# A change to a kernel

A Trainium2 kernel in Tile. Each change is traced through the code before it is run; then its result is given, and at the end why.

## The reference

~~~python
import numpy as np
import jax
import jax.numpy as jnp
def _softmax(x, axis=-1):
    return jax.nn.softmax(x, axis=axis)
def _gelu(x):
    return jax.nn.gelu(x, approximate=True)
def _silu(x):
    return jax.nn.silu(x)
def _sigmoid(x):
    return jax.nn.sigmoid(x)
def _layernorm(x, axis=-1, eps=1e-05):
    m = jnp.mean(x, axis=axis, keepdims=True)
    v = jnp.var(x, axis=axis, keepdims=True)
    return (x - m) / jnp.sqrt(v + eps)
def _scatter_add(tgt, idx, src, axis=0):
    return tgt.at[idx].add(src)
def _segment_sum(src, seg, n):
    return jax.ops.segment_sum(src, seg, n)
kernel_name = 'mk_cond_resid_d1_seqx_r2_f87d8e'
def setup_inputs(seed: int=0):
    np.random.seed(seed)
    _w = jnp.asarray
    def _rec_inputs():
        import jax
        import jax.numpy as jnp
        _rk = jax.random.key(seed)
        x = -7.109e-05 + 0.9999 * jax.random.normal(jax.random.fold_in(_rk, 1), (128, 128, 1024), jnp.float32)
        _lenS = 128 - jax.random.randint(jax.random.fold_in(_rk, 7), (128,), 0, max(1, 128 // 4) + 1, jnp.int32)
        _lenS2 = 128 - jax.random.randint(jax.random.fold_in(_rk, 8), (128,), 0, max(1, 128 // 4) + 1, jnp.int32)
        itok_B_0_7 = jax.random.randint(jax.random.fold_in(_rk, 11), (128,), 0, 8, jnp.int32)
        return (x, itok_B_0_7)
    x, itok_B_0_7 = _rec_inputs()
    def _L0_cond_setup():
        import jax, jax.numpy as jnp
        import numpy as np
        B, C, D, T, N_SUBJECTS = (128, 128, 128, 1024, 8)
        key = jax.random.key(seed)
        kx, ks, kw = jax.random.split(key, 3)
        x = jax.random.normal(kx, (B, C, T), dtype=jnp.float32)
        subjects = jax.random.randint(ks, (B,), 0, N_SUBJECTS, dtype=jnp.int64)
        weights = jax.random.normal(kw, (N_SUBJECTS, C, D), dtype=jnp.float32) * (1.0 / C ** 0.5)
        return {'x': x, 'subjects': subjects, 'weights': weights}
    _L0_cond_all = _L0_cond_setup()
    _L0_cond_in = {k: v for k, v in _L0_cond_all.items() if k in ('weights',)}
    del _L0_cond_all
    return {'x': x, 'itok_B_0_7': itok_B_0_7, 'L0_cond_weights': _L0_cond_in['weights']}
def reference(x, itok_B_0_7, L0_cond_weights):
    import jax
    import jax.numpy as jnp
    def _L0_cond_ref(x, subjects, weights):
        import jax, jax.numpy as jnp
        import numpy as np
        B, C, D, T, N_SUBJECTS = (128, 128, 128, 1024, 8)
        w = weights[subjects]
        out = jnp.einsum('bct,bcd->bdt', x, w)
        return out
    x = x + _L0_cond_ref(x, itok_B_0_7, L0_cond_weights)
    return x
_drawn_inputs = setup_inputs
def setup_inputs(seed=0):
    import zlib
    import numpy as np
    out = dict(_drawn_inputs(seed))
    spreads = {}
    factors = {}
    for name, (base, spread) in spreads.items():
        noise = np.random.default_rng([zlib.crc32(name.encode()), seed]).standard_normal(out[name].shape)
        drawn = base * np.exp(spread * noise) if base else spread * noise
        out[name] = jnp.asarray(drawn.astype(out[name].dtype))
    for name, factor in factors.items():
        out[name] = (out[name] * factor).astype(out[name].dtype)
    return out
~~~

## The kernel

This version passes the check below.

~~~python
from contextlib import ExitStack
import concourse.bass as bass
import concourse.tile as tile
from concourse import mybir
from concourse._compat import with_exitstack
F32 = mybir.dt.float32
I32 = mybir.dt.int32
ALU = mybir.AluOpType
H = 2
P = 2
R = 2
N = 512
IN = 4
OUT = 8
BEHIND = 3
EARLY = 8
LAST = 8
PAIR = 2
WHOLE = 12
DMA = 16
IDLE = 8
ROWS = 4
ALIGN = 4096
QUEUES = {mybir.EngineType.SP: "qSPDynamicHW", mybir.EngineType.Activation: "qActDynamicHW"}
def transfer(nc, engine, out, in_):
    later, nc._always_lower_symbolic_ap = nc._always_lower_symbolic_ap, False
    ins, outs = engine.lower_ap_dma(in_), engine.lower_ap_dma(out)
    nc._always_lower_symbolic_ap = later
    return engine.add_instruction(
        mybir.InstDMACopy(
            name=nc.get_next_instruction_name(),
            engine=engine.engine,
            ins=ins,
            outs=outs,
            mode="Copy",
            cce_op=ALU.bypass,
            queue=QUEUES[engine.engine],
        )
    )
@with_exitstack
def kernel_body(
    ctx: ExitStack,
    tc: tile.TileContext,
    x: bass.AP,
    subjects: bass.AP,
    weights: bass.AP,
    out: bass.AP,
):
    nc = tc.nc
    B, C, T = x.shape
    S, _, D = weights.shape
    A = C // R
    Q = P * H
    NT = B // Q
    SIZE = R * T
    BANKS = SIZE // N
    def sbuf(name, *shape, dtype=F32):
        return ctx.enter_context(nc.sbuf_tensor(name, list(shape), dtype)).ap()
    same = sbuf("same", C, 1, R * D)
    index = sbuf("index", 1, B + 2 * Q, dtype=I32)
    ws = [[sbuf(f"w{u}{p}", C, 1, R * D) for p in range(P)] for u in range(1)]
    room = -(nc.sbuf_base + -nc.sbuf_base % 32) % ALIGN
    if room:
        sbuf("room", C, room // 4)
    x_in = sbuf("x_in", C, IN * P * SIZE)
    x_out = sbuf("x_out", C, OUT * P * SIZE)
    w_all = sbuf("w_all", C, S, R * D)
    ws += [[sbuf(f"w{u}{p}", C, 1, R * D) for p in range(P)] for u in range(1, 2)]
    w_raw = x_out[:A, (OUT * P - 1) * SIZE :]
    zeros = x_out[:, (OUT * P - 2) * SIZE : (OUT * P - 2) * SIZE + N]
    given, near, wrap = (
        x_out[:1, (OUT * P - 3) * SIZE + k * B : (OUT * P - 3) * SIZE + (k + 1) * B].bitcast(I32)
        for k in range(3)
    )
    ps = [
        ctx.enter_context(nc.psum_tensor(f"ps{p}", [C, BANKS, N], F32)).ap() for p in range(P)
    ]
    s_given = tc.alloc_semaphore("s_given")
    s_wall = tc.alloc_semaphore("s_wall")
    s_index = tc.alloc_semaphore("s_index")
    s_zeros = tc.alloc_semaphore("s_zeros")
    s_same = tc.alloc_semaphore("s_same")
    s_sort = tc.alloc_semaphore("s_sort")
    s_product = tc.alloc_semaphore("s_product")
    s_eaten = tc.alloc_semaphore("s_eaten")
    s_added = tc.alloc_semaphore("s_added")
    s_ready = tc.alloc_semaphore("s_ready")
    s_free = tc.alloc_semaphore("s_free")
    s_go = tc.alloc_semaphore("s_go")
    s_room = tc.alloc_semaphore("s_room")
    s_in = [tc.alloc_semaphore(f"s_in{k}") for k in range(IN)]
    s_out = [tc.alloc_semaphore(f"s_out{k}") for k in range(OUT)]
    stores = [(i, 1) for i in range(NT - WHOLE)]
    stores += [(i, PAIR) for i in range(NT - WHOLE, NT, PAIR)]
    stored, counts = {}, [0] * OUT
    for i, n in stores:
        counts[i % OUT] += DMA
        stored[i] = (n, counts[i % OUT])
    def load(i, p):
        at = (i % IN * P + p) * SIZE
        transfer(
            nc,
            nc.scalar,
            x_in[:, at : at + SIZE].rearrange("c (o f) -> c o f", o=1),
            x[i * Q : (i + 1) * Q].rearrange("(h p) (b r) t -> p h b (r t)", p=P, r=ROWS)[p],
        ).then_inc(s_in[i % IN], DMA)
    def store(i, n):
        at = i % OUT * P * SIZE
        return transfer(
            nc,
            nc.sync,
            out[i * Q : (i + n) * Q].rearrange("(g h) (a r) t -> (h a) g (r t)", h=H, r=R),
            x_out[:, at : at + n * P * SIZE].rearrange("a (o f) -> a o f", o=1),
        )
    def subjects_of(at):
        _, subject = nc.values_load_multi_w_load_instructions(
            index[0:1, at],
            engines=[mybir.EngineType.DVE],
            min_val=0,
            max_val=S - 1,
            skip_runtime_bounds_check_because="the index is clamped on the chip above",
        )
        return subject
    def place(u, subject):
        return [
            nc.vector.tensor_tensor(
                ws[u][p][h * A : (h + 1) * A],
                w_all[h * A : (h + 1) * A, bass.ds(subject[h * P + p], 1), :],
                same[h * A : (h + 1) * A],
                ALU.add,
            )
            for p in range(P)
            for h in range(H)
        ]
    def multiply(i):
        nc.tensor.wait_ge(s_go, 1).then_inc(s_go, -1)
        nc.tensor.wait_ge(s_ready, 1).then_inc(s_ready, -1)
        for b in range(BANKS):
            if b % 2 == 0:
                nc.tensor.wait_ge(s_free, 1).then_inc(s_free, -1)
            e, t = divmod(b * N, T)
            for r in range(R):
                for p in range(P):
                    for h in range(H):
                        rows = slice(h * A, (h + 1) * A)
                        at = (i % IN * P + p) * SIZE + r * T + t
                        mm = nc.tensor.matmul(
                            ps[h][p * A : (p + 1) * A, b],
                            ws[i % 2][p][rows, 0, r * D + e * A : r * D + (e + 1) * A],
                            x_in[rows, at : at + N],
                            start=r == 0,
                            stop=r == R - 1,
                        )
            if b % 2 == 1:
                mm.then_inc(s_product, 1)
    def copy(slot, p, half):
        at = slot * (P * SIZE) + (p * SIZE + half * T)
        return nc.vector.tensor_copy(
            x_out[:, bass.ds(at, T)],
            ps[p][:, half * (T // N) : (half + 1) * (T // N)].rearrange("d b n -> d (b n)"),
        )
    def sort(h):
        nc.vector.tensor_copy(
            w_all[h * A : (h + 1) * A].rearrange("c s (r e a) -> c (s r) e a", r=R, e=R),
            w_raw.rearrange("c (g a e) -> c g e a", a=D // R, e=R),
        ).then_inc(s_sort, 1)
    with tc.tile_critical():
        transfer(
            nc,
            nc.scalar,
            w_raw.rearrange("a (s f) -> a s f", s=S),
            weights.rearrange("s (a r) d -> a s (r d)", r=R),
        ).then_inc(s_wall, DMA)
        nc.sync.dma_start(given, subjects.rearrange("(o b) -> o b", o=1)).then_inc(s_given, DMA)
        nc.vector.memset(zeros, 0.0).then_inc(s_zeros, 1)
        nc.tensor.wait_ge(s_zeros, 1)
        for _ in range(IDLE):
            nc.tensor.matmul(ps[P - 1][:, BANKS - 1], zeros[:, :D], zeros, start=True, stop=True)
        nc.vector.memset(index[:, B:], 0).then_inc(s_index, 1)
        nc.gpsimd.wait_ge(s_zeros, 1)
        for h in range(H):
            if h:
                nc.gpsimd.wait_ge(s_same, h)
            nc.gpsimd.affine_select(
                same[:, 0, :],
                same[:, 0, :] if h else zeros[:, : R * D],
                [[2 * C, R], [-2 * C, R], [-1, A]],
                ALU.not_equal,
                1.0,
                base=-h * A,
                channel_multiplier=1,
            ).then_inc(s_same, 1)
        for i in range(NT):
            if i >= IN:
                nc.scalar.wait_ge(s_eaten, i - IN + 1)
            for p in range(P):
                load(i, p)
        nc.vector.wait_ge(s_given, DMA)
        nc.vector.tensor_scalar(near, given, -S, S - 1, ALU.max, ALU.min).then_inc(s_index, 1)
        nc.vector.wait_ge(s_index, 2)
        nc.vector.tensor_scalar(wrap, near, 0, S, ALU.is_lt, ALU.mult).then_inc(s_index, 1)
        nc.vector.wait_ge(s_index, 3)
        nc.vector.tensor_tensor(index[:, :B], near, wrap, ALU.add).then_inc(s_index, 1)
        nc.gpsimd.wait_ge(s_zeros, 1).then_inc(s_room, OUT)
        for i in range(NT):
            if i - OUT in stored:
                n, count = stored[i - OUT]
                nc.gpsimd.wait_ge(s_out[i % OUT], count).then_inc(s_room, n)
            nc.gpsimd.wait_ge(s_in[i % IN], DMA * P * (i // IN + 1)).then_inc(s_ready, 1)
        for i, n in stores[:-1]:
            nc.sync.wait_ge(s_added, i + n + (BEHIND if EARLY <= i < NT - LAST else 0))
            store(i, n).then_inc(s_out[i % OUT], DMA)
        nc.vector.wait_ge(s_index, 4)
        subject = subjects_of(slice(0, 2 * Q))
        nc.vector.wait_ge(s_wall, DMA)
        for h in range(H):
            sort(h)
        nc.vector.wait_ge(s_sort, H)
        nc.vector.wait_ge(s_same, H)
        for u in range(2):
            placed = place(u, subject[u * Q : (u + 1) * Q])
            placed[0].then_inc(s_free, 1)
            placed[-1].then_inc(s_go, 1)
        with nc.vector.Fori(0, NT // 2) as turn:
            for u in range(2):
                subject = subjects_of(bass.ds(turn * (2 * Q) + (u + 2) * Q, Q))
                slot = (turn * 2 + u) % OUT
                nc.vector.wait_ge(s_room, 1).then_inc(s_room, -1)
                for half in range(2):
                    nc.vector.wait_ge(s_product, 1).then_inc(s_product, -1)
                    for p in range(P):
                        copied = copy(slot, p, half)
                        if half and not p:
                            copied.then_inc(s_eaten, 1)
                    copied.then_inc(s_free, 1)
                placed = place(u, subject)
                placed[0].then_inc(s_added, 1)
                placed[-1].then_inc(s_go, 1)
        with nc.tensor.Fori(0, NT // IN):
            for i in range(IN):
                multiply(i)
    with tc.tile_critical() as waits:
        for i, n in stores[:-1]:
            if i >= NT - OUT:
                nc.scalar.wait_ge(s_out[i % OUT], stored[i][1])
    last = store(*stores[-1])
    tc.add_manual_dep(
        last.ins,
        waits.name,
        mybir.DependencyInfo(mybir.DependencyClass.NoSync, mybir.DependencyReason.SCHED_ONLY),
        reason="the end of the program waits for it",
    )
_INS = ["x", "itok_B_0_7", "L0_cond_weights"]
_OUTS = [((128, 128, 1024), "float32")]
def kernel(**inputs):
    import numpy as _np
    import concourse.bacc as _bacc
    import concourse.tile as _tile
    from concourse import mybir as _mybir
    from concourse.bass_utils import run_bass_kernel_spmd as _run
    nc = _bacc.Bacc("TRN2", target_bir_lowering=False, num_devices=1)
    arrays, args = {}, []
    for name in _INS:
        a = _np.ascontiguousarray(inputs[name])
        arrays[f"in_{name}_dram"] = a
        args.append(nc.dram_tensor(f"in_{name}_dram", a.shape, _mybir.dt.from_np(a.dtype), kind="ExternalInput").ap())
    for i, (shape, dtype) in enumerate(_OUTS):
        dt = _mybir.dt.from_np(_np.dtype(dtype))
        args.append(nc.dram_tensor(f"out_{i}_dram", shape, dt, kind="ExternalOutput").ap())
    with _tile.TileContext(nc) as tc:
        kernel_body(tc, *args)
    r = _run(nc, [arrays], core_ids=[0])
    return r.results[0]["out_0_dram"]
~~~

## The check

Each version is built for the chip and then run in the instruction-level simulator with its race detector on. The run must end, and the outputs must be finite and agree with the reference within bounds. A version can fail by a data race, a semaphore race, a deadlock, NaN or inf, wrong values, a read of memory that it has not written, or a refusal by the build. The simulator fills memory that was never written with NaN and refuses most reads of bytes that still belong to an earlier tile. Tile gives a tile its slot at its first write; tiles of one tag take their slots in the order in which the code first writes them, while other ready work may be reordered; a deadlock over slots is found when the kernel is built.

## Change 1, to the kernel above

~~~diff
--- before.py
+++ after.py
@@ -12,14 +12,11 @@
 N = 512
 IN = 4
 OUT = 8
-BEHIND = 3
-EARLY = 8
-LAST = 8
 PAIR = 2
 WHOLE = 12
 DMA = 16
-IDLE = 8
-ROWS = 4
+IDLE = 6
+ROWS = 8
 ALIGN = 4096
 QUEUES = {mybir.EngineType.SP: "qSPDynamicHW", mybir.EngineType.Activation: "qActDynamicHW"}
 def transfer(nc, engine, out, in_):
@@ -57,6 +54,7 @@
     def sbuf(name, *shape, dtype=F32):
         return ctx.enter_context(nc.sbuf_tensor(name, list(shape), dtype)).ap()
     same = sbuf("same", C, 1, R * D)
+    mark = sbuf("mark", 1, OUT)
     index = sbuf("index", 1, B + 2 * Q, dtype=I32)
     ws = [[sbuf(f"w{u}{p}", C, 1, R * D) for p in range(P)] for u in range(1)]
     room = -(nc.sbuf_base + -nc.sbuf_base % 32) % ALIGN
@@ -66,7 +64,8 @@
     x_out = sbuf("x_out", C, OUT * P * SIZE)
     w_all = sbuf("w_all", C, S, R * D)
     ws += [[sbuf(f"w{u}{p}", C, 1, R * D) for p in range(P)] for u in range(1, 2)]
-    w_raw = x_out[:A, (OUT * P - 1) * SIZE :]
+    w_raw = x_out[:, (OUT * P - 1) * SIZE : (OUT * P - 1) * SIZE + S * D]
+    pick = x_out[:, (OUT * P - 1) * SIZE + S * D :].rearrange("c (r p) -> c r p", p=C)[:, :R]
     zeros = x_out[:, (OUT * P - 2) * SIZE : (OUT * P - 2) * SIZE + N]
     given, near, wrap = (
         x_out[:1, (OUT * P - 3) * SIZE + k * B : (OUT * P - 3) * SIZE + (k + 1) * B].bitcast(I32)
@@ -80,14 +79,16 @@
     s_index = tc.alloc_semaphore("s_index")
     s_zeros = tc.alloc_semaphore("s_zeros")
     s_same = tc.alloc_semaphore("s_same")
+    s_pick = tc.alloc_semaphore("s_pick")
+    s_picked = tc.alloc_semaphore("s_picked")
     s_sort = tc.alloc_semaphore("s_sort")
-    s_product = tc.alloc_semaphore("s_product")
+    s_ready = tc.alloc_semaphore("s_ready")
+    s_go = tc.alloc_semaphore("s_go")
     s_eaten = tc.alloc_semaphore("s_eaten")
-    s_added = tc.alloc_semaphore("s_added")
-    s_ready = tc.alloc_semaphore("s_ready")
-    s_free = tc.alloc_semaphore("s_free")
-    s_go = tc.alloc_semaphore("s_go")
-    s_room = tc.alloc_semaphore("s_room")
+    s_product, s_added, s_free, s_room = (
+        [tc.alloc_semaphore(f"s_{name}{p}") for p in range(P)]
+        for name in ("product", "added", "free", "room")
+    )
     s_in = [tc.alloc_semaphore(f"s_in{k}") for k in range(IN)]
     s_out = [tc.alloc_semaphore(f"s_out{k}") for k in range(OUT)]
     stores = [(i, 1) for i in range(NT - WHOLE)]
@@ -96,14 +97,17 @@
     for i, n in stores:
         counts[i % OUT] += DMA
         stored[i] = (n, counts[i % OUT])
-    def load(i, p):
-        at = (i % IN * P + p) * SIZE
+    def load(k, p, turn=None):
+        at = (k % IN * P + p) * SIZE
+        first = k * Q + p * H
+        if turn is not None:
+            first = turn * (IN * Q) + first
         transfer(
             nc,
             nc.scalar,
-            x_in[:, at : at + SIZE].rearrange("c (o f) -> c o f", o=1),
-            x[i * Q : (i + 1) * Q].rearrange("(h p) (b r) t -> p h b (r t)", p=P, r=ROWS)[p],
-        ).then_inc(s_in[i % IN], DMA)
+            x_in[:, at : at + SIZE],
+            x[bass.ds(first, H)].rearrange("h (b r) t -> (h b) (r t)", r=ROWS),
+        ).then_inc(s_in[k % IN], DMA)
     def store(i, n):
         at = i % OUT * P * SIZE
         return transfer(
@@ -125,7 +129,7 @@
         return [
             nc.vector.tensor_tensor(
                 ws[u][p][h * A : (h + 1) * A],
-                w_all[h * A : (h + 1) * A, bass.ds(subject[h * P + p], 1), :],
+                w_all[h * A : (h + 1) * A, bass.ds(subject[p * H + h], 1), :],
                 same[h * A : (h + 1) * A],
                 ALU.add,
             )
@@ -136,40 +140,61 @@
         nc.tensor.wait_ge(s_go, 1).then_inc(s_go, -1)
         nc.tensor.wait_ge(s_ready, 1).then_inc(s_ready, -1)
         for b in range(BANKS):
-            if b % 2 == 0:
-                nc.tensor.wait_ge(s_free, 1).then_inc(s_free, -1)
-            e, t = divmod(b * N, T)
+            if b < BANKS // 2:
+                for p in range(P):
+                    nc.tensor.wait_ge(s_free[p], 1 + p).then_inc(s_free[p], -1 - p)
             for r in range(R):
-                for p in range(P):
+                for p in reversed(range(P)):
                     for h in range(H):
+                        bank = b * 2 % BANKS + (b * 2 // BANKS + h) % 2
+                        e, t = divmod(bank * N, T)
                         rows = slice(h * A, (h + 1) * A)
+                        cols = slice((h ^ p) * A, ((h ^ p) + 1) * A)
                         at = (i % IN * P + p) * SIZE + r * T + t
                         mm = nc.tensor.matmul(
-                            ps[h][p * A : (p + 1) * A, b],
+                            ps[p][cols, bank],
                             ws[i % 2][p][rows, 0, r * D + e * A : r * D + (e + 1) * A],
                             x_in[rows, at : at + N],
                             start=r == 0,
                             stop=r == R - 1,
                         )
-            if b % 2 == 1:
-                mm.then_inc(s_product, 1)
-    def copy(slot, p, half):
-        at = slot * (P * SIZE) + (p * SIZE + half * T)
+                        if r == R - 1 and b >= BANKS // 2:
+                            mm.then_inc(s_product[p], 1)
+    def half_of(slot, half):
+        at = slot * (P * SIZE) + half * T
+        banks = slice(half * (T // N), (half + 1) * (T // N))
+        return at, banks
+    def copy(slot, half):
+        at, banks = half_of(slot, half)
         return nc.vector.tensor_copy(
-            x_out[:, bass.ds(at, T)],
-            ps[p][:, half * (T // N) : (half + 1) * (T // N)].rearrange("d b n -> d (b n)"),
-        )
-    def sort(h):
-        nc.vector.tensor_copy(
-            w_all[h * A : (h + 1) * A].rearrange("c s (r e a) -> c (s r) e a", r=R, e=R),
-            w_raw.rearrange("c (g a e) -> c g e a", a=D // R, e=R),
+            x_out[:, bass.ds(at, T)], ps[0][:, banks].rearrange("d b n -> d (b n)")
+        )
+    def swap(slot, half, h):
+        at, banks = half_of(slot, half)
+        return nc.scalar.copy(
+            x_out[h * A : (h + 1) * A, bass.ds(at + SIZE, T)],
+            ps[1][(1 - h) * A : (2 - h) * A, banks].rearrange("d b n -> d (b n)"),
+        )
+    def sort(engine, r):
+        engine(
+            w_all.rearrange("c s (r e a) -> c r s e a", r=R, e=R)[:, r],
+            ps[0][:, r * R : (r + 1) * R].rearrange("c g (s a e) -> c (g s) e a", a=A, e=R),
         ).then_inc(s_sort, 1)
+    def take(i):
+        slot = i % OUT if isinstance(i, int) else i
+        nc.scalar.wait_ge(s_room[1], 1).then_inc(s_room[1], -1)
+        for half in range(2):
+            nc.scalar.wait_ge(s_product[1], H).then_inc(s_product[1], -H)
+            for h in range(H):
+                swap(slot, half, h).then_inc(s_free[1], 1)
+        nc.scalar.copy(mark[:, bass.ds(slot, 1)], same[:1, 0, :1]).then_inc(s_added[1], 1)
     with tc.tile_critical():
+        load(0, 0)
         transfer(
             nc,
             nc.scalar,
-            w_raw.rearrange("a (s f) -> a s f", s=S),
-            weights.rearrange("s (a r) d -> a s (r d)", r=R),
+            w_raw.rearrange("c (s d) -> c s d", s=S),
+            weights.rearrange("s c d -> c s d"),
         ).then_inc(s_wall, DMA)
         nc.sync.dma_start(given, subjects.rearrange("(o b) -> o b", o=1)).then_inc(s_given, DMA)
         nc.vector.memset(zeros, 0.0).then_inc(s_zeros, 1)
@@ -178,6 +203,15 @@
             nc.tensor.matmul(ps[P - 1][:, BANKS - 1], zeros[:, :D], zeros, start=True, stop=True)
         nc.vector.memset(index[:, B:], 0).then_inc(s_index, 1)
         nc.gpsimd.wait_ge(s_zeros, 1)
+        nc.gpsimd.affine_select(
+            pick.rearrange("c r (h b) -> c r h b", h=H),
+            zeros[:, : R * C].rearrange("c (r h b) -> c r h b", r=R, h=H),
+            [[-1, R], [0, H], [-R, A]],
+            ALU.not_equal,
+            1.0,
+            base=0,
+            channel_multiplier=1,
+        ).then_inc(s_pick, 1)
         for h in range(H):
             if h:
                 nc.gpsimd.wait_ge(s_same, h)
@@ -190,51 +224,71 @@
                 base=-h * A,
                 channel_multiplier=1,
             ).then_inc(s_same, 1)
-        for i in range(NT):
-            if i >= IN:
-                nc.scalar.wait_ge(s_eaten, i - IN + 1)
+        for p in range(P):
+            nc.gpsimd.wait_ge(s_same, H).then_inc(s_room[p], OUT)
+        for k in range(IN):
             for p in range(P):
-                load(i, p)
+                if (k, p) != (0, 0):
+                    load(k, p)
+        nc.tensor.wait_ge(s_pick, 1)
+        nc.tensor.wait_ge(s_wall, DMA)
+        for r in range(R):
+            for g in range(S * D // N):
+                nc.tensor.matmul(
+                    ps[0][:, r * R + g],
+                    pick[:, r],
+                    w_raw[:, g * N : (g + 1) * N],
+                    start=True,
+                    stop=True,
+                ).then_inc(s_picked, 1)
+        nc.scalar.wait_ge(s_picked, S * D // N * R)
+        sort(nc.scalar.copy, 1)
+        with nc.scalar.Fori(0, NT // IN - 1) as turn:
+            for k in range(IN):
+                take((turn * IN + k) % OUT)
+                nc.scalar.wait_ge(s_eaten, 1).then_inc(s_eaten, -1)
+                for p in range(P):
+                    load(IN + k, p, turn)
+        for i in range(NT - IN, NT):
+            take(i)
         nc.vector.wait_ge(s_given, DMA)
         nc.vector.tensor_scalar(near, given, -S, S - 1, ALU.max, ALU.min).then_inc(s_index, 1)
         nc.vector.wait_ge(s_index, 2)
         nc.vector.tensor_scalar(wrap, near, 0, S, ALU.is_lt, ALU.mult).then_inc(s_index, 1)
         nc.vector.wait_ge(s_index, 3)
         nc.vector.tensor_tensor(index[:, :B], near, wrap, ALU.add).then_inc(s_index, 1)
-        nc.gpsimd.wait_ge(s_zeros, 1).then_inc(s_room, OUT)
         for i in range(NT):
             if i - OUT in stored:
                 n, count = stored[i - OUT]
-                nc.gpsimd.wait_ge(s_out[i % OUT], count).then_inc(s_room, n)
+                for p in range(P):
+                    nc.gpsimd.wait_ge(s_out[i % OUT], count).then_inc(s_room[p], n)
             nc.gpsimd.wait_ge(s_in[i % IN], DMA * P * (i // IN + 1)).then_inc(s_ready, 1)
         for i, n in stores[:-1]:
-            nc.sync.wait_ge(s_added, i + n + (BEHIND if EARLY <= i < NT - LAST else 0))
+            for p in range(P):
+                nc.sync.wait_ge(s_added[p], i + n)
             store(i, n).then_inc(s_out[i % OUT], DMA)
         nc.vector.wait_ge(s_index, 4)
         subject = subjects_of(slice(0, 2 * Q))
-        nc.vector.wait_ge(s_wall, DMA)
-        for h in range(H):
-            sort(h)
-        nc.vector.wait_ge(s_sort, H)
+        nc.vector.wait_ge(s_picked, S * D // N * R)
+        sort(nc.vector.tensor_copy, 0)
+        nc.vector.wait_ge(s_sort, R)
         nc.vector.wait_ge(s_same, H)
         for u in range(2):
             placed = place(u, subject[u * Q : (u + 1) * Q])
-            placed[0].then_inc(s_free, 1)
+            placed[0].then_inc(s_free[0], 1)
+            placed[1].then_inc(s_free[1], 2)
             placed[-1].then_inc(s_go, 1)
         with nc.vector.Fori(0, NT // 2) as turn:
             for u in range(2):
                 subject = subjects_of(bass.ds(turn * (2 * Q) + (u + 2) * Q, Q))
                 slot = (turn * 2 + u) % OUT
-                nc.vector.wait_ge(s_room, 1).then_inc(s_room, -1)
+                nc.vector.wait_ge(s_room[0], 1).then_inc(s_room[0], -1)
                 for half in range(2):
-                    nc.vector.wait_ge(s_product, 1).then_inc(s_product, -1)
-                    for p in range(P):
-                        copied = copy(slot, p, half)
-                        if half and not p:
-                            copied.then_inc(s_eaten, 1)
-                    copied.then_inc(s_free, 1)
+                    nc.vector.wait_ge(s_product[0], H).then_inc(s_product[0], -H)
+                    copied = copy(slot, half).then_inc(s_free[0], 1)
                 placed = place(u, subject)
-                placed[0].then_inc(s_added, 1)
+                placed[0].then_inc(s_added[0], 1)
+                placed[1].then_inc(s_eaten, 1)
                 placed[-1].then_inc(s_go, 1)
         with nc.tensor.Fori(0, NT // IN):
             for i in range(IN):
~~~

### Trace

1. Hunks in order.
   - Constants: BEHIND, EARLY and LAST go; IDLE 8→6; ROWS 4→8.
   - A new SBUF `mark` [1, 8].
   - `w_raw` becomes 128 partitions × 1024 floats, and `pick` takes the next 1024 floats (first 256 used).
   - New semaphores s_pick and s_picked. product, added, free and room become one per p.
   - `load` takes pairs of adjacent batches and an optional loop index.
   - `place` indexes `subject[p * H + h]`.
   - `multiply` gets new banks and columns. `copy` serves ps[0] on VectorE, and `swap` serves ps[1] on ScalarE.
   - `sort` reads PSUM. `take` is a ScalarE loop body. The prologue gains a selection matmul.
   - s_eaten is now decremented.

2. Space. `same` 1024 B, `mark` padded to 32, `index` 544 and two ws tiles at 2048 give 3648 B above the base, where 3616 stood. `room` rounds up to 4096. If the base is aligned, the later tensors do not move: 4 + 64 + 128 + 8 + 2 = 206 KiB, below about 208. The base itself is not printed.

3. Is the weight permutation right? The select value is c − r − 2b, so `pick[c, r, h*64+b]` is 1 exactly at c = 2b + r. The matmul puts weights[s, 2b+r, d] into partition h*64+b, bank 2r+g, with s = 4g + s'. `sort` reads `(s a e)` with a=64, e=2 and writes `(e a)` at w_all's r part, so column e*64+a is d = 2a+e. The old layout was the same, now on both partition halves. Bounds: 15*2048+1024 up to 16*2048 is 1024 floats, so `(r p)` gives 8 groups, of which two are used.

4. Who writes those bytes first? PE waits `s_pick` 1 and `s_wall` 16. Four matmuls raise s_picked to 4, and S*D//N*R = 4. ScalarE reads banks 2,3 of ps[0] and VectorE banks 0,1, so no bank is shared. VectorE waits `s_sort` 2 before `place`, so the ScalarE half of w_all is finished. `placed[0]` releases s_free[0] only after that, which protects ps[0].

5. Load layout. The source `(h b) (r t)` is 32 × 8192 and contiguous; the destination is 128 × 2048. Flat order gives partition h*64+a channels 2a and 2a+1 of batch first+h. Counts agree at 262144. A 32 KiB source run against an 8 KiB destination run is a mismatch of shape only, and partitions come from dim 0. Batch is i*4 + 2p + h, matching `subject[p * H + h]`.

6. Multiply banks by hand. b=0: h0→0, h1→1. b=1: h0→2, h1→3. b=2: h0→1, h1→0. b=3: h0→3, h1→2. Every bank gets both halves of its columns, h^p. Do two row tiles meet in one bank? Within one b they use different banks of each ps[p]; a bank returns only two b later, in its other column half. The Trainium skill's PSUM page warns of such a collision in one bank × quadrant, and the arrangement avoids it: the two row tiles of a bank write different column halves, so different quadrants. `start` at b=2 clears only `has_written` bits, not data, so the finished other half survives.

7. Output position. e = bank*512 // 1024 equals the half, so the channel is 2m+e. ps[0] holds batch h at half h. ps[1] holds it at half 1−h, and `swap` reads `(1 - h) * A` into `h * A`. The store expects batch 2g+h at partition half h, piece g; these agree. ScalarE reading at start 64 and writing at start 0 is quadrant aligned; the Trainium skill states no bar to it.

8. Free counts. Start: s_free[0] = 2, s_free[1] = 4. Tile 0 takes 1 and 2 at b=0, then 1 and 2 at b=1. VectorE gives 1 per half; the two swaps give 2 per half. Can ScalarE's increments meet tile 0's waits in place of VectorE's? A swap needs s_product[1] ≥ 2, raised at b=2 after both waits took all four. So the producers are ordered.

9. Product counts. At b=2 each p gets two increments, again at b=3, and each consumer takes two per half. Since p runs 1 then 0, the last matmul of a tile raises s_product[0]. `The Trainium skill`'s TensorE page says matmuls complete in program order, so VectorE's second wait covers all reads of ws and x_in, p=1 included. Then `place` may overwrite ws[u], and `placed[1]` may raise s_eaten.

10. ScalarE loop: turn 0..6, k 0..3. Turn 0, k 0: take tile 0, wait s_eaten, load tile 4 at batch 16 into slot 0. Turn 3, k 2: take 14, load 18. Turn 6, k 3: take 27, load 31 at first = 28+96 = 124, with p=1 at 126..127. Takes 28..31 follow. s_eaten gets 32 and loses 28; the leftover gates nothing. s_in[k] reaches 32 per round, and the next round starts only after that tile is consumed.

11. Stores and room. SP waits s_added[0] and s_added[1] ≥ i+n. s_added[1] rides on the `mark` copy after the swaps; ScalarE is strict FIFO, so the swaps precede it. `mark` reads `same`: written by GpSimd, and s_room[1] is raised only after `wait_ge(s_same, H)`, which closes that read. Tile 8 needs the ninth room unit, given after s_out[0] ≥ 16. Pair store 20 gives 2 at i=28, covering 29.

12. Scratch reuse. given lies in slot 6 p=1, zeros in slot 7 p=0, w_raw and pick in slot 7 p=1. Tile 6 and 7 writers need products that follow s_go, hence s_index 4, s_same 2 and the selection matmuls on PE.

13. Could it stall? ScalarE issues eight loads and the weights without waiting on compute, then s_picked. GpSimd runs pick, same and room, then waits for tile 0. VectorE places after s_sort. At i=8 GpSimd waits for store 0, which needs only tile 0. No cycle appears. The final store still follows the first critical block, whose exit waits are not printed.

14. Weighing. No fault was found. The riskiest new access is ScalarE's read of ps[1] beside PE writes, closed by `nc.scalar.wait_ge(s_product[1], H)` and the s_free[1] counts. Remaining doubt sits on the builder's handling of the register-addressed load in `transfer`, and on the shifted-partition copy. The forecast is a pass.

Verdict before the run: it passes the check (chance of passing: 83 in 100).

### Result

The version passed the check. It also gave the right result on a Trainium2 chip.

## Why change 1 passed

A near version read memory that it had not written, or went out of bounds:

~~~text
RuntimeError: Attempt to read data for sbuf tensor mark (id: 7) accessed memory that's uninitialized
~~~

From that version to this one:

~~~diff
--- before.py
+++ after.py
@@ -55,5 +55,5 @@
         return ctx.enter_context(nc.sbuf_tensor(name, list(shape), dtype)).ap()
     same = sbuf("same", C, 1, R * D)
-    mark = sbuf("mark", 1, 1)
+    mark = sbuf("mark", 1, OUT)
     index = sbuf("index", 1, B + 2 * Q, dtype=I32)
     ws = [[sbuf(f"w{u}{p}", C, 1, R * D) for p in range(P)] for u in range(1)]
@@ -188,5 +188,5 @@
             for h in range(H):
                 swap(slot, half, h).then_inc(s_free[1], 1)
-        nc.scalar.copy(mark, mark).then_inc(s_added[1], 1)
+        nc.scalar.copy(mark[:, bass.ds(slot, 1)], same[:1, 0, :1]).then_inc(s_added[1], 1)
     with tc.tile_critical():
         load(0, 0)
~~~

The place that could most easily break is the completion marker of ScalarE. Its semaphore `s_added[1]` rides on an extra copy after the swaps.

The near version wrote `nc.scalar.copy(mark, mark)` with `mark` of one element. Nothing printed writes `mark` before that copy reads it. The message names exactly this tensor: "sbuf tensor mark (id: 7) accessed memory that's uninitialized". The deciding rule, that a read of unwritten SBUF is refused, comes from the check's text and the message.

This version reads `same[:1, 0, :1]` instead. GpSimd writes that element, and `nc.gpsimd.wait_ge(s_same, H).then_inc(s_room[p], OUT)` comes before any `take` can pass `nc.scalar.wait_ge(s_room[1], 1)`. So the source is written and ordered, and `mark` is only written.

The width `OUT` gives each slot its own element. An element is written again eight tiles later, after another unit of `s_room[1]`. That unit follows the earlier tile's store, which waited on `s_added[1]`. A one-element `mark` with `same` as its source is not run.

The trace in hindsight. The forecast was right. A clause is false and decided nothing: step 3 says that the weight layout is "now on both partition halves", but the old `sort(h)`, called for each `h`, already wrote both halves of `w_all`; what is new is that `w_raw` spans all 128 partitions and a matmul does the duplication. Step 11 decided it: it asks who writes `same` and closes the read with `wait_ge(s_same, H)`, the near version's fault. It did not ask why `mark` has `OUT` elements. Its "ScalarE is strict FIFO, so the swaps precede it" takes completion order from queue order. The pass shows the detector accepts it, and the chip result was right. Step 14's doubts about the register-addressed load and the shifted-partition copy are settled by the pass and the correct chip result. Step 2 left the base unprinted and step 13 the exit waits; the build shows that the tensors fit, though not where the base lies, and the run ended.

To carry over. When a change adds a small copy only to carry a semaphore increment, check who writes its source before the first execution and what orders that write, and check what orders each rewrite of its destination.
